# A change to a kernel

A Trainium2 kernel in Tile for eight cores. Each change is traced through the code before it is run; then its result is given, and at the end why.

## The inputs

From the reference program:

~~~python
kernel_name = 'mk_adaln_d1_jaxref_r4_8fd093'
~~~

The reference program's inputs, by name, type and shape, before any split over the cores:

~~~text
L0_attn_x: bfloat16 [4, 2048, 256]
L0_attn_Wq_down: bfloat16 [256, 1024]
L0_attn_Wk_down: bfloat16 [256, 1024]
L0_attn_Wv_down: bfloat16 [256, 1024]
L0_attn_Wq_up_c: bfloat16 [64, 8]
L0_attn_Wq_up_e: bfloat16 [64, 8]
L0_attn_Wk_up_c: bfloat16 [64, 8]
L0_attn_Wk_up_e: bfloat16 [64, 8]
L0_attn_Wv_up: bfloat16 [64, 16]
L0_attn_Wc: bfloat16 [256, 256]
L0_ffn_gate_w: bfloat16 [12, 256]
L0_ffn_expert_bias: bfloat16 [12]
L0_ffn_w1: bfloat16 [8, 512, 256]
L0_ffn_w2: bfloat16 [8, 256, 512]
L0_c: bfloat16 [4, 256]
L0_wmod: bfloat16 [256, 1536]
~~~

## The kernel

This version passes the check below. Parts that the changes do not touch are left out, as marked.

~~~python
import contextlib
import numpy as np
import ml_dtypes
import concourse.bass as bass
import concourse.tile as tile
from concourse import mybir
F32 = mybir.dt.float32
BF = mybir.dt.bfloat16
F16 = mybir.dt.float16
I32 = mybir.dt.int32
ACT = mybir.ActivationFunctionType
ALU = mybir.AluOpType
AX = mybir.AxisListType
PS = bass.MemoryType.PSUM
SHIFT = 45.0
DEN_MAX = 1e30
NSUB = 32
NP = "L0_attn_"
CH = [(0, 256), (256, 256), (512, 256), (768, 128), (896, 128)]
LAG = 6
DVE_BUDGET = [1200.0, 800.0, 750.0, 750.0, 750.0]
BUDGET = [1500.0, 750.0, 680.0, 680.0, 680.0]
GAP = "gap"
def input_shard_spec():
    e8 = ("core_a", "core_b", "hbm")
    return {
        "L0_attn_x": (("core_a", "core_b"), None, None),
        "L0_c": (("core_a", "core_b"), None),
        "L0_ffn_w1": (e8, None, None),
        "L0_ffn_w2": (e8, None, None),
    }
def _tables():
# ... lines 33 to 63 left out
    rep = lambda a: np.tile(a, (1, 4, 1)).astype(np.float16)
# ... lines 65 to 67 left out
def kernel(tc, ins, outs):
    nc = tc.nc
    out = outs[0]
    T = _tables()
    dram = {k: nc.inline_tensor(v, name="tab_" + k) for k, v in T.items()}
    par = nc.sync.snap(nc.sync.partition_id() % 2)
    PE, DVE, ACTE, POOL = nc.tensor, nc.vector, nc.scalar, nc.gpsimd
    def open_pools(st):
        e = st.enter_context
        return (e(tc.tile_pool(name="work", bufs=2)), e(tc.tile_pool(name="pt", bufs=8)),
                e(tc.tile_pool(name="aps", bufs=1, space=PS)), e(tc.tile_pool(name="mps", bufs=1, space=PS)))
    def open_s(st):
        return st.enter_context(tc.tile_pool(name="sps", bufs=2, space=PS))
    with contextlib.ExitStack() as es:
        es.enter_context(tc.manual_schedule())
        cp = es.enter_context(tc.tile_pool(name="const", bufs=1))
        es2 = contextlib.ExitStack()
        wp, pp, aps, mps = open_pools(es2)
        sps = None
        pend = []
        half = []
        tail = [False]
        rot = {"i": 0, "f": 0, "ffn": False}
        def bank(i, dt):
            return mps.tile([128, 512 if dt == F32 else 1024], dt, name=f"b{i}")
        def flush_pend():
            while pend:
                f, k = pend.pop(0)
                f(k)
        def mm_ps(dt=F32, hold=False):
            rot["i"] += 1
            i = rot["i"] % 3
            if rot.get(i) and pend:
                flush_pend()
            rot[i] = hold
            return bank(i, dt)
        def f1_ps():
            if tail[0]:
                return big_ps()
            return mm_ps(F32, True)
        def big_ps(dt=F32):
            if sps is None:
                return pps.tile([128, 512 if dt == F32 else 1024], dt, name="f")
            if not half:
                for t in (s_pair(), s_pair()):
                    half.append(t)
                half[:] = [t[:, k, :] for k in range(2) for t in half]
            half.append(half.pop(0))
            ps = half[-1]
            return ps if dt == F32 else ps.bitcast(dt)
        def s_pair():
            return sps.tile([128, 2, 512], F32, name="s")
        xin = ins[NP + "x"][0]
        xw = xin.rearrange("(w i two) c -> two i w c", two=2, i=64)
        X = cp.tile([128, 16, 256], BF, name="X")
        def load_x(a, b):
            nc.sync.dma_start(out=X[0:64, a:b, :], in_=xw[bass.ds(par, 1), :, a:b, :].squeeze(0))
            nc.sync.dma_start(out=X[64:128, a:b, :], in_=xw[bass.ds(1 - par, 1), :, a:b, :].squeeze(0))
        pro = contextlib.ExitStack()
        pps = pro.enter_context(tc.tile_pool(name="pps", bufs=4, space=PS))
        prp = pro.enter_context(tc.tile_pool(name="pro", bufs=1))
        load_x(0, 4)
        cT = cp.tile([128, 2], BF, name="cT")
        ACTE.dma_start(out=cT[:], in_=ins["L0_c"].rearrange("o (h p) -> p (o h)", p=128), allow_slow_non_contiguous=True)
        idb = cp.tile([128, 128], BF, name="idb")
        ACTE.dma_start(out=idb[:], in_=dram["idb"][:, :])
        wu = {}
        wd = {}
        wmod = cp.tile([128, 2, 1536], BF, name="wmod")
        wmv = ins["L0_wmod"].rearrange("(h p) l -> p h l", p=128)
        def load_wu(n, eng):
            d = 16 if n == "v_up" else 8
            wu[n] = prp.tile([128, d], BF, name="wu" + n)
            eng.dma_start(out=wu[n][0:64, :], in_=ins[f"{NP}W{n}"][:, :])
            eng.dma_start(out=wu[n][64:128, :], in_=ins[f"{NP}W{n}"][:, :])
        def load_wd(n):
            wd[n] = prp.tile([128, 2, 1024], BF, name="wd" + n)
            wv = ins[f"{NP}W{n}_down"].rearrange("(h p) l -> p h l", p=128)
            for a in ((0, 512) if n == "k" else (0,)):
                b = 512 if n == "k" else 1024
                nc.sync.dma_start(out=wd[n][:, :, a:a + b], in_=wv[:, :, a:a + b])
        load_wu("k_up_c", POOL)
        load_wu("k_up_e", POOL)
        load_wu("q_up_c", POOL)
        load_wu("q_up_e", POOL)
        load_wd("k")
        load_wd("q")
        nc.sync.dma_start(out=wmod[:, :, 0:512], in_=wmv[:, :, 0:512])
        idh = cp.tile([128, 128], F16, name="idh")
        nc.sync.dma_start(out=idh[:], in_=dram["idh"][:, :])
        tk = cp.tile([128, 2048], F16, name="tk")
        cq = cp.tile([128, 1024], F16, name="cq")
        sq = cp.tile([128, 1024], F16, name="sq")
        mask = cp.tile([128, 64], BF, name="mask")
        tri = cp.tile([128, NSUB], F32, name="tri")
        onec = cp.tile([128, 1], F32, name="onec")
        bsel = cp.tile([128, 4], F16, name="bsel")
        def load_tab(t, n, a, b):
            nc.sync.dma_start(out=t[:, a:b], in_=dram[n][bass.ds(par, 1), :, a:b].squeeze(0))
        nc.sync.dma_start(out=onec[:], in_=dram["onec"][:, :])
        nc.sync.dma_start(out=bsel[:], in_=dram["bsel"][:, :])
        load_tab(tk, "tk", 0, 512)
        load_tab(cq, "cq", 0, 256)
        load_tab(sq, "sq", 0, 256)
        load_wd("v")
        load_wu("v_up", nc.sync)
        nc.sync.dma_start(out=tri[:], in_=dram["tri"][:, :])
        load_tab(mask, "mask", 0, 64)
        load_x(4, 8)
        load_tab(tk, "tk", 512, 1024)
        load_tab(cq, "cq", 256, 512)
        load_tab(sq, "sq", 256, 512)
        w1n = cp.tile([128, 4, 256], BF, name="w1n")
        nc.sync.dma_start(out=w1n[:], in_=ins["L0_ffn_w1"][0].rearrange("(b p) c -> p b c", p=128))
        w2n = cp.tile([128, 2, 512], BF, name="w2n")
        nc.sync.dma_start(out=w2n[:], in_=ins["L0_ffn_w2"][0].rearrange("(b p) f -> p b f", p=128))
        nc.sync.dma_start(out=wmod[:, :, 512:1536], in_=wmv[:, :, 512:1536])
        load_x(8, 16)
        load_tab(tk, "tk", 1024, 2048)
        load_tab(cq, "cq", 512, 1024)
        load_tab(sq, "sq", 512, 1024)
        XO = cp.tile([128, 8, 256], BF, name="XO")
        nc.sync.dma_start(out=XO[:], in_=xin.rearrange("(j r two) c -> two r j c", two=2, r=128)[bass.ds(par, 1)].squeeze(0))
        wc = cp.tile([128, 2, 256], BF, name="wc")
        nc.sync.dma_start(out=wc[:], in_=ins[NP + "Wc"].rearrange("(h p) l -> p h l", p=128))
        gw = cp.tile([12, 256], BF, name="gw")
        nc.sync.dma_start(out=gw[:], in_=ins["L0_ffn_gate_w"][:, :])
        eb = cp.tile([128, 12], BF, name="eb")
        nc.sync.dma_start(out=eb[:], in_=ins["L0_ffn_expert_bias"][:].partition_broadcast(128))
        bd = {}
        spec = {"ka": (32, [(0, "k_up_c", 0), (8, "k_up_e", 0), (16, "k_up_e", 1)]),
                "qa": (32, [(0, "q_up_c", 0), (8, "q_up_e", 0), (16, "q_up_e", 0)]),
                "qb": (32, [(8, "q_up_e", 1), (16, "q_up_e", 1)]),
                "v": (16, [(0, "v_up", 0)])}
        for vn, (width, _) in spec.items():
            bd[vn] = prp.tile([128, 2 * width], F16, name="bd" + vn)
            POOL.memset(bd[vn][:], 0.0)
        def bd_fill(vn):
            width, parts = spec[vn]
            for hh in range(2):
                sl = slice(64 * hh, 64 * hh + 64)
                for (off, src, rot) in parts:
                    s = wu[src]
                    o = bd[vn][sl, hh * width + off:hh * width + off + s.shape[1]]
                    if not rot:
                        POOL.tensor_copy(out=o, in_=s[sl, :])
                    else:
                        ov = o.rearrange("p (i two) -> p i two", two=2)
                        sv = s[sl, :].rearrange("p (i two) -> p i two", two=2)
                        POOL.tensor_scalar(out=ov[:, :, 0], in0=sv[:, :, 1], scalar1=-1.0, scalar2=None, op0=ALU.mult)
                        POOL.tensor_copy(out=ov[:, :, 1], in_=sv[:, :, 0])
        for vn in ("ka", "qa", "qb"):
            bd_fill(vn)
        kblk = [cp.tile([128, 4 * NSUB], F16, name=f"kblk{g}") for g in range(4)]
        mzs = [cp.tile([128, 4, 128], F16, name=f"mz{i}") for i in range(2)]
        for m in mzs:
            POOL.memset(m[:], 0.0)
        bd_fill("v")
        zer = cp.tile([128, 272], BF, name="zer")
        POOL.memset(zer[:], 0.0)
        V = cp.tile([128, 16, 16, 17], BF, name="V")
        POOL.memset(V[:, :, :, 16:17], 1.0)
        th0 = wp.tile([128, 2], F32, name="th0")
        ACTE.activation(th0[:], cT[:], ACT.Tanh, scale=0.5)
        DVE.scalar_tensor_tensor(out=th0[:], in0=th0[:], scalar=1.0, in1=cT[:], op0=ALU.add, op1=ALU.mult)
        sc = cp.tile([128, 2], BF, name="sc")
        DVE.tensor_scalar(out=sc[:], in0=th0[:], scalar1=0.5, scalar2=None, op0=ALU.mult)
        modc = cp.tile([128, 4, 2], F32, name="modc")
        def mod_cols(ks, ms):
            ps = mm_ps()
            for k, m in zip(ks, ms):
                for h in range(2):
                    for kk in range(2):
                        PE.matmul(ps[:, 2 * k + h:2 * k + h + 1], wmod[:, kk, m * 256 + h * 128:m * 256 + h * 128 + 128], sc[:, kk:kk + 1], start=kk == 0, stop=kk == 1)
            k0 = ks[0]
            DVE.tensor_scalar(out=modc[:, k0, :], in0=ps[:, 2 * k0:2 * k0 + 2], scalar1=0.0, scalar2=None, op0=ALU.add)
            DVE.tensor_scalar(out=modc[:, k0 + 1, :], in0=ps[:, 2 * k0 + 2:2 * k0 + 4], scalar1=1.0, scalar2=None, op0=ALU.add)
        nhalf = cp.tile([128, 4], F32, name="nhalf")
        POOL.memset(nhalf[:], -0.5)
        def rsqrt(dst, src, n, eng=None):
            if eng is POOL:
                v = wp.tile([128, n], F32, name=f"rs_v{n}")
                POOL.tensor_scalar(out=v[:], in0=src, scalar1=1e-5, scalar2=None, op0=ALU.add)
                POOL.tensor_tensor(out=dst, in0=v[:], in1=nhalf[:, 0:n], op=ALU.pow)
                return
            v = wp.tile([128, n], F32, name=f"rs_v{n}")
            DVE.tensor_scalar(out=v[:], in0=src, scalar1=1e-5, scalar2=None, op0=ALU.add)
            y = wp.tile([128, n], I32, name=f"rs_y{n}")
            DVE.tensor_scalar(out=y[:], in0=v[:].bitcast(I32), scalar1=1, scalar2=None, op0=ALU.arith_shift_right)
            DVE.tensor_scalar(out=y[:], in0=y[:], scalar1=-1.0, scalar2=float(0x5F3759DF), op0=ALU.mult, op1=ALU.add)
            yf = y[:].bitcast(F32)
            t = wp.tile([128, n], F32, name=f"rs_t{n}")
            for it in range(2):
                o = dst if it == 1 else yf
                DVE.tensor_tensor(out=t[:], in0=yf, in1=yf, op=ALU.mult)
                DVE.scalar_tensor_tensor(out=t[:], in0=t[:], scalar=-0.5, in1=v[:], op0=ALU.mult, op1=ALU.mult)
                DVE.scalar_tensor_tensor(out=o, in0=t[:], scalar=1.5, in1=yf, op0=ALU.add, op1=ALU.mult)
        hT = cp.tile([128, 2, 16, 128], F16, name="hT")
        lnt = {}
        def ln_stats(a, b, eng=None):
            n = b - a
            st = wp.tile([128, n, 6], F32, name=f"st{n}")
            mv = wp.tile([128, n, 2], F32, name=f"mv{n}")
            for w in range(n):
                if w % 2 == 0:
                    yield (0, 680, "")
                DVE.bn_stats(out=st[:, w, :], in_=X[:, a + w, :])
            yield GAP
            for w in range(n):
                DVE.bn_aggr(out=mv[:, w, :], in_=st[:, w, :])
            rstd = wp.tile([128, n], F32, name=f"rstd{n}")
            rsqrt(rstd[:], mv[:, :, 1], n, eng or POOL)
            for w in range(n):
                lnt[a + w] = (mv[:, w, 0:1], rstd[:, w:w + 1])
            yield GAP
            yield GAP
        zt = {}
        def ln_z(i, eng=None):
            z = wp.tile([128, 256], F16, name="z", bufs=6)
            (eng or DVE).tensor_scalar(out=z[:], in0=X[:, i, :], scalar1=lnt[i][0], scalar2=lnt[i][1], op0=ALU.subtract, op1=ALU.mult)
            zt[i] = z
        def ln_t(a, ps):
            for w in range(4):
                for h in range(2):
                    PE.transpose(ps[:, h * 512 + w * 128:h * 512 + w * 128 + 128], zt[a + w][:, h * 128:h * 128 + 128], idh[:])
        def ln_h(a, h, ps, dve=False):
            if dve:
                DVE.tensor_scalar(out=hT[:, h, a:a + 4, :].rearrange("p a b -> p (a b)"), in0=ps[:, h * 512:h * 512 + 512], scalar1=modc[:, 1, h:h + 1], scalar2=modc[:, 0, h:h + 1], op0=ALU.mult, op1=ALU.add)
                return
            ACTE.activation(hT[:, h, a:a + 4, :].rearrange("p a b -> p (a b)"), ps[:, h * 512:h * 512 + 512], ACT.Identity, bias=modc[:, 0, h:h + 1], scale=modc[:, 1, h:h + 1])
        dT = {}
        def fold_t(n, eng_copy):
            dT[n] = prp.tile([128, 8, 256], F16, name="wdT" + n)
            for i in range(2):
                ps = big_ps(BF)
                for b in range(4):
                    for h in range(2):
                        PE.transpose(ps[:, b * 256 + h * 128:b * 256 + h * 128 + 128], wd[n][:, h, (4 * i + b) * 128:(4 * i + b) * 128 + 128], idb[:])
                eng_copy(out=dT[n][:, 4 * i:4 * i + 4, :].rearrange("p a b -> p (a b)"), in_=ps[:])
        weff = {}
        def fold_m(vn, n, eng_copy):
            width = spec[vn][0]
            weff[vn] = cp.tile([128, 2, 16 * width], F16, name="weff" + vn)
            for h in range(2):
                ps = big_ps()
                for b in range(8):
                    PE.matmul(ps[:, b * 2 * width:(b + 1) * 2 * width], dT[n][:, b, h * 128:h * 128 + 128], bd[vn][:], start=True, stop=True)
                eng_copy(out=weff[vn][:, h, :], in_=ps[:, 0:16 * width])
        act_copy = lambda out, in_: ACTE.copy(out, in_)
        dve_copy = lambda out, in_: DVE.tensor_copy(out=out, in_=in_)
        kT = [cp.tile([128, 16, 128], F16, name=f"kT{g}") for g in range(4)]
        qT = [cp.tile([128, 1024], F16, name=f"qT{g}") for g in range(4)]
        def k_proj(g, a, b):
            n = 128 * (b - a)
            ps = mm_ps()
            for h in range(2):
                PE.matmul(ps[:, 0:n], weff["ka"][:, h, g * 128:g * 128 + 128], hT[:, h, a:b, :], start=h == 0, stop=h == 1)
            DVE.scalar_tensor_tensor(out=kT[g][:, a:b, :].rearrange("p a b -> p (a b)"), in0=ps[:, 0:n], scalar=onec[:], in1=tk[:, 128 * a:128 * b], op0=ALU.add, op1=ALU.mult)
        def v_proj(w2):
            ps = mm_ps()
            for w in range(2):
                for h in range(2):
                    PE.matmul(ps[:, w * 256:w * 256 + 256], hT[:, h, 2 * w2 + w, :], weff["v"][:, h, :], start=h == 0, stop=h == 1)
            ACTE.copy(V[:, 2 * w2:2 * w2 + 2, :, 0:16], ps[:].rearrange("p (w h d) -> p w h d", w=2, h=16))
        def kblk_fill(g):
            POOL.tensor_tensor(out=kblk[g][:].rearrange("p (e k) -> p e k", e=4), in0=kT[g][:, 0, 0:NSUB].unsqueeze(1).to_broadcast([128, 4, NSUB]),
                               in1=bsel[:].unsqueeze(2).to_broadcast([128, 4, NSUB]), op=ALU.mult)
        mzi = [0]
        def q_steps(g, q0, w):
# ... lines 337 to 340 left out
            for h in range(2):
                PE.matmul(pa[:, 0:w], weff["qa"][:, h, g * 128:g * 128 + 128], hT[:, h, q0 // 64:(q0 + w) // 64, 0:64], start=h == 0, stop=h == 1)
            ta = wp.tile([128, 256], F16, name="ta")
            DVE.tensor_tensor(out=ta[:, 0:w], in0=pa[:, 0:w], in1=cq[:, cs], op=ALU.mult)
            yield (1.03 * w, 1.9 * w, "m")
            pb = mm_ps()
            for h in range(2):
                PE.matmul(pb[:, 0:w], weff["qb"][:, h, g * 128:g * 128 + 128], hT[:, h, q0 // 64:(q0 + w) // 64, 0:64], start=h == 0, stop=h == 1)
            tb = wp.tile([128, 256], F16, name="tb")
            DVE.tensor_tensor(out=tb[:, 0:w], in0=pb[:, 0:w], in1=sq[:, cs], op=ALU.mult)
            DVE.tensor_tensor(out=qT[g][:, cs], in0=ta[:, 0:w], in1=tb[:, 0:w], op=ALU.add)
            for _ in range(4):
                yield GAP
            yield (60 * nj, 300 + 180 * nj, "m")
            ps = mm_ps()
            for j in range(nj):
                PE.matmul(ps[:, j * 4 * NSUB:(j + 1) * 4 * NSUB], qT[g][:, q0 + 128 * j:q0 + 128 * j + 128], kblk[g][:], start=True, stop=True)
            mx = wp.tile([128, 4, 4], F32, name="mx")
            src = ps[:, 0:nj * 4 * NSUB].rearrange("p (j h k) -> p j h k", j=nj, h=4)
            if q0 == 0:
                tm = wp.tile([128, 4, NSUB], F32, name="tm")
                DVE.tensor_tensor(out=tm[:], in0=src[:, 0], in1=tri[:].unsqueeze(1).to_broadcast([128, 4, NSUB]), op=ALU.add)
                DVE.tensor_reduce(out=mx[:, 1:nj, :], in_=src[:, 1:nj], axis=AX.X, op=ALU.max)
                DVE.tensor_reduce(out=mx[:, 0, :], in_=tm[:], axis=AX.X, op=ALU.max)
            else:
                DVE.tensor_reduce(out=mx[:, 0:nj, :], in_=src, axis=AX.X, op=ALU.max)
            mz = mzs[mzi[0] % 2]
            mzi[0] += 1
            DVE.tensor_scalar(out=mz[:, 0:nj, :].rearrange("p j (h r) -> p j h r", r=32)[:, :, :, 24], in0=mx[:, 0:nj, :], scalar1=SHIFT, scalar2=-1.0, op0=ALU.add, op1=ALU.mult)
            for _ in range(4):
                yield GAP
            yield (60 * nj, 1.25 * w, "m")
            psr = mm_ps()
            for j in range(nj):
                PE.matmul(psr[:, j * 128:j * 128 + 128], mz[:, j, :], idh[:], start=True, stop=True)
            DVE.tensor_tensor(out=qT[g][:, cs], in0=qT[g][:, cs], in1=psr[:, 0:w], op=ALU.add)
        def prep(g, ka, kb, q0, w):
            for a in range(ka, kb, 4):
                b = min(a + 4, kb)
                yield (131 * (b - a), 165 * (b - a) + 0, "m")
                k_proj(g, a, b)
                if a == 0:
                    kblk_fill(g)
            yield from q_steps(g, q0, w)
        def drain(gen):
            for _ in gen:
                pass
        drain(ln_stats(0, 4, DVE))
        for i in range(4):
            ln_z(i)
        fold_t("k", act_copy)
        fold_t("q", act_copy)
        mod_cols((0, 1), (0, 1))
        pz = mm_ps(F16)
        ln_t(0, pz)
        fold_m("ka", "k", dve_copy)
        for h in range(2):
            ln_h(0, h, pz, True)
        fold_m("qa", "q", act_copy)
        fold_m("qb", "q", act_copy)
        first = [prep(g, 0, 4, 0, 256) for g in range(4)]
        def adv(g):
            r = GAP
            while r == GAP:
                r = next(first[g], None)
            while r is not None and r != GAP:
                r = next(first[g], None)
        adv(0)
        adv(1)
        fold_t("v", act_copy)
        adv(0)
        adv(0)
        adv(2)
        fold_m("v", "v", act_copy)
        adv(1)
        adv(1)
        for w2 in range(2):
            v_proj(w2)
        WO = cp.tile([128, 2048], BF, name="WO")
        WT = cp.tile([128, 8, 2048], BF, name="WT")
        w1T = WT[:, :, 0:1024].rearrange("p e (h f) -> p e h f", h=2)
        w2T = WT[:, :, 1024:2048].rearrange("p e (b d) -> p e b d", b=4)
        pro.close()
        sps = open_s(es2)
        def expert_t():
            yield (550, 0, "m")
            ps = mm_ps(BF)
            for h in range(2):
                for b in range(4):
                    PE.transpose(ps[:, h * 512 + b * 128:h * 512 + b * 128 + 128], w1n[:, b, h * 128:h * 128 + 128], idb[:])
            act_copy(WO[:, 0:1024], ps[:])
            yield GAP
            yield (550, 0, "m")
            ps = mm_ps(BF)
            for b in range(4):
                for h in range(2):
                    PE.transpose(ps[:, b * 256 + h * 128:b * 256 + h * 128 + 128], w2n[:, h, b * 128:b * 128 + 128], idb[:])
            act_copy(WO[:, 1024:2048], ps[:])
            for p in range(4):
# ... lines 440 to 447 left out
        scb = cp.tile([128, 2, 128], BF, name="scb")
# ... lines 449 to 451 left out
        def consts():
# ... lines 453 to 455 left out
            def gate_bc(m, nm):
                ps = mm_ps()
                for kk in range(2):
                    PE.matmul(ps[:, 0:256], scb[:, kk, :], wmod[:, kk, m * 256:m * 256 + 256], start=kk == 0, stop=kk == 1)
                v = wp.tile([128, 256], F32, name="gab", bufs=1)
                ACTE.copy(v[:], ps[:, 0:256])
                s = wp.tile([128, 256], F32, name="gsg", bufs=1)
                g = cp.tile([128, 256], F32, name=nm)
# ... lines 464 to 471 left out
            gbh = cp.tile([128, 256], BF, name="gbh")
            POOL.tensor_scalar(out=gbh[:], in0=cst["gb"][:], scalar1=0.5, scalar2=None, op0=ALU.mult)
            dg = cp.tile([128, 2, 256], F16, name="dg")
# ... lines 475 to 481 left out
            wcg = cp.tile([128, 2, 256], F16, name="wcg")
# ... lines 483 to 486 left out
            gwT = cp.tile([128, 2, 12], F16, name="gwT")
            ps = mm_ps(BF)
            for h in range(2):
                PE.transpose(ps[:, h * 16:h * 16 + 12], gw[:, h * 128:h * 128 + 128], idb[0:12, 0:12])
            DVE.tensor_copy(out=gwT[:], in_=ps[:, 0:32].rearrange("p (h d) -> p h d", h=2)[:, :, 0:12])
            cst["gwT"] = gwT
            cst["gbh"] = gbh
        def scale_w2():
            for e in range(8):
                POOL.tensor_tensor(out=w2T[:, e], in0=w2T[:, e], in1=cst["gbh"][:].unsqueeze(1).to_broadcast([128, 4, 256]), op=ALU.mult)
                yield GAP
                yield GAP
# ... lines 499 to 513 left out
        def v_late(a, b):
            for w2 in range(a // 2, b // 2):
                yield (530, 0, "m")
                v_proj(w2)
        y = cp.tile([128, 8, 256], F16, name="y")
# ... lines 519 to 535 left out
        units = []
        for c in range(len(CH)):
            bl = bins_of(c)
            for g in range(4):
                for bi in range(0, len(bl), 2):
                    two = bl[bi:bi + 2]
                    sup = dict(c=c, g=g, segs=[s for b in two for s in b])
                    for pr in range(2):
                        o = 0
                        for k, b in enumerate(two):
                            units.append(dict(c=c, g=g, segs=b, pr=pr, sup=sup if pr + k == 0 else None, of=sup, o=o, late=2 * pr + k >= 2 * len(two) - 2, first=bi + pr + k == 0, last=bi + k == len(bl) - 1 and pr == 1))
                            o += sum(s[2] for s in b)
        start = {}
        for i, u in enumerate(units):
            start.setdefault((u["c"], u["g"]), i)
        def emit_s(u):
            sup = u["sup"]
            if sup is None:
                return
            g = sup["g"]
            half.clear()
            ss = [s_pair() for _ in range(2)]
            o = 0
            for kb, q0, w in sup["segs"]:
                for e in range(4):
                    rw = slice(32 * e, 32 * e + 32)
                    PE.matmul(ss[e // 2][:, e % 2, o:o + w], kT[g][rw, kb, :], qT[g][rw, q0:q0 + w], start=True, stop=True, skip_group_check=True)
                o += w
            sup["P"] = []
            for s in ss:
                P = pp.tile([128, 2, 512], BF, name="P")
                ACTE.activation(P[:, :, 0:o], s[:, :, 0:o], ACT.Exp)
                sup["P"].append(P)
        def emit_mask(u):
            P = u["of"]["P"][u["pr"]]
            o = u["o"]
            for kb, q0, w in u["segs"]:
                if kb * 64 >= CH[u["c"]][0]:
                    DVE.tensor_tensor(out=P[:, :, o:o + 64], in0=P[:, :, o:o + 64], in1=mask[:].unsqueeze(1).to_broadcast([128, 2, 64]), op=ALU.min)
                o += w
        accs = {}
        rc = cp.tile([128, 8, 16, 1], F32, name="rc")
        def emit_pv(u):
            c, g = u["c"], u["g"]
            Q0, W = CH[c]
            nj = W // 128
            if u["first"]:
                acc = accs[0] = aps.tile([128, 4, 4, 17], F32, name="acc")
                n = nj * 68
                PE.matmul(acc[:].rearrange("p a b c -> p (a b c)")[:, 0:n], zer[:, 0:128], zer[:, 0:n], start=True, stop=False, skip_group_check=True)
            acc = accs[0]
            P = u["of"]["P"][u["pr"]]
            o = u["o"]
            for kb, q0, w in u["segs"]:
                q = q0 - Q0
                e0 = q + w
                while q < e0:
                    n = 128 - q % 128
                    for e in range(2):
                        hd = 2 * u["pr"] + e
                        oo = o + q - (q0 - Q0)
                        PE.matmul(acc[q % 128:q % 128 + n, q // 128, hd, :], P[:, e, oo:oo + n], V[:, kb, 4 * g + hd, :],
                                  start=False, stop=False, skip_group_check=True)
                    q += n
                o += w
            if u["last"]:
                r = rc[:, Q0 // 128:Q0 // 128 + nj, 4 * g:4 * g + 4]
                DVE.reciprocal(r, acc[:, 0:nj, :, 16:17])
                DVE.tensor_tensor(out=y[:, Q0 // 128:Q0 // 128 + nj, 64 * g:64 * g + 64].rearrange("p j (h d) -> p j h d", h=4), in0=acc[:, 0:nj, :, 0:16],
                                  in1=r.to_broadcast([128, nj, 4, 16]), op=ALU.mult)
        ff = {}
        def gaps(c):
            if c < len(CH) - 1:
                yield GAP
                yield GAP
        def pre(c):
            q0, w = CH[c]
            nj = w // 128
            J = q0 // 128
            rot["ffn"] = True
            x1 = fp.tile([128, 2, 256], F32, name="x1", bufs=2)[:, 0:nj]
            yT = fp.tile([128, 2, 256], F16, name="yT")[:, :, 0:w]
            yield (120 * nj, 300 * nj, "m")
            ps = mm_ps(F16)
            for j in range(nj):
                for h in range(2):
                    PE.transpose(ps[:, h * 512 + j * 128:h * 512 + j * 128 + 128], y[:, J + j, h * 128:h * 128 + 128], idh[:])
            DVE.tensor_copy(out=yT, in_=ps[:].rearrange("p (h n) -> p h n", h=2)[:, :, 0:w])
            yield from gaps(c)
            yield from gaps(c)
            st = fp.tile([128, 4, 6], F32, name="st2")
            mv = fp.tile([128, 4, 2], F32, name="mv2")
            n2 = min(2, nj)
            for j2 in range((nj + 1) // 2):
                if c == len(CH) - 1:
                    warm = mm_ps()
                    for _ in range(6):
                        PE.matmul(warm[:, 0:272], zer[:, 0:128], zer[:], start=True, stop=True)
                yield (270 * n2, 680 * n2, "m")
                ps = mm_ps()
                for jj in range(n2):
                    j = 2 * j2 + jj
                    for h in range(2):
                        PE.matmul(ps[:, jj * 256:jj * 256 + 256], yT[:, h, j * 128:j * 128 + 128], cst["wcg"][:, h, :], start=h == 0, stop=h == 1)
                DVE.tensor_tensor(out=x1[:, 2 * j2:2 * j2 + n2, :], in0=ps[:, 0:256 * n2].rearrange("p (a b) -> p a b", a=n2), in1=XO[:, J + 2 * j2:J + 2 * j2 + n2, :], op=ALU.add)
                for jj in range(n2):
                    DVE.bn_stats(out=st[:, 2 * j2 + jj, :], in_=x1[:, 2 * j2 + jj, :])
            yield from gaps(c)
            for j in range(nj):
                DVE.bn_aggr(out=mv[:, j, :], in_=st[:, j, :])
            rstd = fp.tile([128, 4], F32, name="rstd2")
            rsqrt(rstd[:, 0:nj], mv[:, 0:nj, 1], nj, POOL if c else DVE)
            yield from gaps(c)
            yield from gaps(c)
            z2 = fp.tile([128, 2, 256], F16, name="z2")
# ... lines 651 to 656 left out
            if c == len(CH) - 1:
                warm = mm_ps()
                for _ in range(14):
                    PE.matmul(warm[:, 0:272], zer[:, 0:128], zer[:], start=True, stop=True)
            h2T = fp.tile([128, 2, 256], F16, name="h2T", bufs=2)
            yield (120 * nj, 150 + 2.4 * w, "m")
            ps = mm_ps(F16)
            for j in range(nj):
                for h in range(2):
                    PE.transpose(ps[:, h * 512 + j * 128:h * 512 + j * 128 + 128], z2[:, j, h * 128:h * 128 + 128], idh[:])
            for h in range(2):
                DVE.tensor_scalar(out=h2T[:, h, 0:w], in0=ps[:, h * 512:h * 512 + w], scalar1=modc[:, 3, h:h + 1], scalar2=modc[:, 2, h:h + 1], op0=ALU.mult, op1=ALU.add)
            yield from gaps(c)
            yield from gaps(c)
            gt = fp.tile([128, 4, 12], F32, name="gt", bufs=2)[:, 0:nj]
            wz = fp.tile([128, 4], F32, name="wz", bufs=2)
            R = fp.tile([128, 2, 256], BF, name="R", bufs=2)[:, 0:nj]
# ... lines 674 to 676 left out
            for j in range(nj):
                for h in range(2):
                    PE.matmul(ps[:, j * 12:j * 12 + 12], h2T[:, h, j * 128:j * 128 + 128], cst["gwT"][:, h, :], start=h == 0, stop=h == 1)
            sh = [128, nj, 12]
            lg = fp.tile([128, 4, 12], F32, name="lg")[:, 0:nj]
            DVE.tensor_tensor(out=lg, in0=ps[:, 0:12 * nj].rearrange("p (a b) -> p a b", a=nj), in1=eb[:].unsqueeze(1).to_broadcast(sh), op=ALU.add)
            t8 = fp.tile([128, 4, 8], F32, name="t8")
            for j in range(nj):
                DVE.max(out=t8[:, j, :], in_=lg[:, j, :])
            gv = fp.tile([128, 4, 12], F32, name="gv")[:, 0:nj]
            mk = fp.tile([128, 4, 12], F32, name="mk")[:, 0:nj]
# ... lines 688 to 693 left out
            if c == len(CH) - 1:
                df = fp.tile([128, 1], F32, name="df")
# ... lines 696 to 707 left out
            sm = fp.tile([128, 4], F32, name="sm")[:, 0:nj]
# ... lines 709 to 713 left out
        def main(c):
            q0, w = CH[c]
            nj = w // 128
            J = q0 // 128
# ... lines 718 to 723 left out
            def second(e, j2):
                ps = mm_ps()
                for jj in range(n2):
                    j = n2 * j2 + jj
                    if e == 8:
                        for h in range(2):
                            PE.matmul(ps[:, jj * 256:jj * 256 + 256], h2T[:, h, j * 128:j * 128 + 128], cst["dg"][:, h, :], start=h == 0, stop=h == 1)
                    else:
                        for b in range(4):
                            PE.matmul(ps[:, jj * 256:jj * 256 + 256], hid[e][:, b, j * 128:j * 128 + 128], w2T[:, e, b, :], start=b == 0, stop=b == 3)
                for jj in range(n2):
                    j = n2 * j2 + jj
                    g = wz[:, j:j + 1] if e == 8 else gt[:, j, e:e + 1]
                    DVE.scalar_tensor_tensor(out=R[:, j, :] if e == 7 else x1[:, j, :], in0=ps[:, jj * 256:jj * 256 + 256], scalar=g, in1=x1[:, j, :], op0=ALU.mult, op1=ALU.add)
            def act_half(k):
                if k not in cur:
                    return
                e, b0, ps = cur.pop(k)
                if c == len(CH) - 1:
                    ACTE.activation(hid[e][:, b0:b0 + nb, :].rearrange("p b n -> p (b n)"), ps, ACT.Silu)
                    return
                t = fp.tile([128, 512], F16, name="tht", bufs=3)
                ACTE.activation(t[:], ps, ACT.Tanh, scale=0.5)
                DVE.scalar_tensor_tensor(out=hid[e][:, b0:b0 + nb, :].rearrange("p b n -> p (b n)"), in0=t[:], scalar=1.0, in1=ps, op0=ALU.add, op1=ALU.mult)
            todo = [(8, j2) for j2 in range(nj // n2)]
            for k, (e, b0) in enumerate(steps):
                if b0 == 0 and e >= 3:
                    while any(t[0] == 8 or t[0] <= e - 3 for t in todo):
                        if ff.get("gate", -1) < c:
# ... lines 753 to 758 left out
                if b0 == 0:
                    hid[e] = fp.tile([128, 1024], F16, name="hid", bufs=4)[:, 0:4 * w]
                    hid[e] = hid[e].rearrange("p (b n) -> p b n", b=4)
                ps = f1_ps()
                for b in range(nb):
                    for h in range(2):
                        PE.matmul(ps[:, b * w:b * w + w], w1T[:, e, h, (b0 + b) * 128:(b0 + b) * 128 + 128], h2T[:, h, 0:w], start=h == 0, stop=h == 1)
                cur[k] = (e, b0, ps[:, 0:512])
                pend.append((act_half, k))
                if tail[0] and k >= 1:
                    act_half(k - 1)
                if k >= 3 and steps[k - 3][1] + nb == 4:
                    todo += [(steps[k - 3][0], j2) for j2 in range(nj // n2)]
                if todo and k >= 2 and ff.get("gate", -1) >= c:
                    t = todo.pop(0)
                    yield (n2 * (526 if t[0] < 8 else 263), n2 * 330, "m")
# ... lines 775 to 786 left out
        def gather(c, R, J, a, n):
            every = gp.tile([128, 8, 512], BF, name="every")[:, :, 0:n * 256]
# ... lines 789 to 792 left out
            def flush():
                ov = out.rearrange("b (j r two) c -> two j r b c", two=2, r=128)
                ev = every.rearrange("p (b two) (j d) -> p two j b d", two=2, j=n)
                for j in range(n):
                    for t in range(2):
                        eng = nc.sync if (c < len(CH) - 1 or t == 0) else ACTE
                        eng.dma_start(out=ov[t, J + a + j], in_=ev[:, t, j])
            flushes.append((now[0] + 30, flush))
        gathers = []
        def poll(force=False):
            while flushes and (force or flushes[0][0] <= now[0]):
                flushes.pop(0)[1]()
                if gathers and not flushes:
                    gather(*gathers.pop(0))
            if gathers and not flushes:
                gather(*gathers.pop(0))
                if force:
                    poll(True)
        flushes = []
        now = [0]
        fpool = {}
        class Lazy:
            def __init__(self, n):
                self.n = n
            def tile(self, *a, **k):
                if self.n not in fpool:
                    fpool[self.n] = es2.enter_context(tc.tile_pool(name=self.n, bufs=1))
                return fpool[self.n].tile(*a, **k)
        fp, gp = Lazy("ffn"), Lazy("gat")
        def chain(*gens):
            for gn in gens:
                yield from gn
        S0 = start
        NU = len(units)
        at = lambda n: (lambda i: i >= n)
        D = 8
        done = set()
        aft = lambda n, *names: (lambda i: i >= n and all(x in done for x in names))
        even, odd = [], []
        for c, (q0, lead) in enumerate(((0, 99), (256, 24), (512, 32), (768, 32))):
            for g in range(4):
                if (c, g) in ((0, 0), (0, 1)):
                    continue
                gen = (lambda g=g: first[g]) if c == 0 else (lambda g=g, q0=q0: prep(g, q0 // 64, q0 // 64 + 4, q0, 256))
                (odd if g % 2 else even).append([gen, aft(S0[c, g] - lead, *([] if c == 0 else ["ln%d" % c])), S0[c, g] - (4 if c == 0 else D)])
        late = []
        for c in (1, 2, 3):
            w = 4 * c
            late.append([lambda w=w, c=c: chain(ln_late(w), mark("ln%d" % c)), aft(S0[c, 0] - (72 if c != 2 else 56)), S0[c, 0] - (12 if c == 1 else 30)])
            late.append([lambda w=w: v_late(w, w + 4), aft(S0[c, 0] - (8 if c == 1 else 30)), S0[c, 0]])
        misc = [
            [expert_t, aft(1), S0[1, 2]],
            [scale_w2, aft(0, "cst"), S0[3, 0]],
        ]
        misc2 = [[lambda: chain(consts(), mark("cst")), aft(12), S0[1, 2]]]
        def mark(n):
            done.add(n)
            yield GAP
        LAST = len(CH) - 1
        pres = [[(lambda c=c: pre(c)), aft(S0[c + 1, 0] + LAG + 2 if c < LAST else NU + LAG, "cst"), 10 ** 5] for c in range(LAST + 1)]
        mains = [[(lambda c=c: main(c)), (lambda i, c=c: ff.get("pre", -1) >= c), 10 ** 5] for c in range(LAST + 1)]
        streams = [late, even, odd, misc, misc2, mains, pres]
        used = [0]
        def peek(st, i):
            while st:
                j = st[0]
                if len(j) == 3:
                    if not j[1](i):
                        return None
                    j.append(j[0]())
                    j.append(next(j[3], None))
                if j[4] is not None:
                    return j[4]
                st.pop(0)
            return None
        def grant(st):
            j = st[0]
            j[4] = next(j[3], None)
        credit = dcredit = 0.0
        pvq = []
        for i in range(NU + LAG):
            now[0] = i
            flush_pend()
            if i < NU:
                for st_ in streams:
                    while st_ and st_[0][2] <= i:
                        if peek(st_, 10 ** 6) is not None:
                            grant(st_)
                emit_s(units[i])
            if 3 <= i <= NU + 2:
                emit_mask(units[i - 3])
            if i >= LAG:
                pvq.append(units[i - LAG])
            if pvq and not (len(pvq) <= 3 and pvq[0]["first"] and i > LAG and i < NU):
                while pvq:
                    emit_pv(pvq.pop(0))
            uu = units[min(i, NU - 1)]
            b = BUDGET[uu["c"]] * sum(t[2] for t in uu["segs"]) / 512
            credit = min(credit + b, 1000)
            dcredit = min(dcredit + DVE_BUDGET[uu["c"]], 1.5 * DVE_BUDGET[uu["c"]])
            m = 0
            tot = 0
            lim = 1 if rot["ffn"] else 2
            go = True
            blocked = set()
            while go:
                go = False
                for si, st_ in enumerate(streams):
                    if si in blocked or credit <= 0 or dcredit <= 0:
                        continue
                    r = peek(st_, i)
                    if r is None:
                        blocked.add(si)
                    elif r == GAP:
                        grant(st_)
                        blocked.add(si)
                    elif credit < 0.4 * r[0] or (r[2] == "m" and tot >= 2) or (r[2] == "f" and not uu["late"]):
                        continue
                    else:
                        if r[2] == "m":
                            m += 1
                            tot += 1
                        elif r[2] == "f":
                            m = 0
                        credit -= r[0]
                        dcredit -= r[1]
                        grant(st_)
                        go = True
            poll()
        flush_pend()
        tail[0] = True
        rmin = cp.tile([128, 1], F32, name="rmin")
        DVE.tensor_reduce(out=rmin[:], in_=rc[:].rearrange("p a b c -> p (a b c)"), axis=AX.X, op=ALU.min)
        unsafe = cp.tile([128, 2], BF, name="unsafe")
        DVE.tensor_scalar(out=unsafe[:], in0=rmin[:].to_broadcast([128, 2]), scalar1=DEN_MAX ** -1, scalar2=None, op0=ALU.is_lt)
        unsafe8 = cp.tile([128, 8, 2], BF, name="unsafe8")
        def spread():
            with tc.collective(replica_groups=[list(range(8))], shared_outs=[unsafe8[:]], sems=1) as cc:
                (recv,) = cc.sems
                inc = cc.remote_dma_broadcast_einops(unsafe8[:], unsafe[:], remote_sem=recv, repeat="R p f -> S p R f")
                cc.wait_inc(recv, inc, acquire=[unsafe8[:]])
        flag = cp.tile([1, 1], I32, name="flag")
        def flag_sum():
            ps = mm_ps()
            PE.matmul(ps[0:1, 0:16], V[:, 0, 0, 16:17], unsafe8[:].rearrange("p a b -> p (a b)"), start=True, stop=True)
            DVE.tensor_reduce(out=flag[:], in_=ps[0:1, 0:16], axis=AX.X, op=ALU.max)
        dum = wp.tile([128, 2], F32, name="th0")
        ACTE.activation(dum[:], cT[:], ACT.Silu)
        late_steps = 0
        while any(streams):
            now[0] += 1
            if ff.get("gate", -1) == LAST:
                late_steps += 1
                if late_steps == 2:
                    spread()
                if late_steps == 8:
                    flag_sum()
            for st_ in streams:
                for _ in range(2):
                    if peek(st_, 10 ** 4) is not None:
                        grant(st_)
            if ff.get("gate", -1) == LAST:
                poll()
        for k in range(late_steps + 1, 9):
            {2: spread, 8: flag_sum}.get(k, lambda: None)()
        poll(True)
        def redo():
            mq = fp.tile([128, 2, 256], F32, name="x1", bufs=2)
            for e in range(2):
                nc.sync.dma_start(out=mq[:, e, :], in_=dram["maskq"][bass.ds(par, 1)].squeeze(0))
            ms = fp.tile([128, 2, 256], F32, name="x1", bufs=2)
            for g in range(4):
                for j in range(8):
                    qb = fp.tile([128, 2, 256], F16, name="z2")[:].rearrange("p a (b n) -> p (a b) n", b=2)
                    POOL.tensor_tensor(out=qb, in0=qT[g][:, 128 * j:128 * j + 128].unsqueeze(1).to_broadcast([128, 4, 128]), in1=bsel[:].unsqueeze(2).to_broadcast([128, 4, 128]), op=ALU.mult)
                    pm = wp.tile([128, 4, NSUB], F32, name="tm")
                    for k in range(j + 1):
                        for e in range(0, 4, 2):
                            ps = mm_ps()
                            for i in range(2):
                                PE.matmul(ps[:, 256 * i:256 * i + 256], qb[:, e + i, :], kT[g][:, 2 * k:2 * k + 2, :], start=True, stop=True)
                            sv = ps[:].rearrange("p (a b) -> p a b", a=2)
                            if k == j:
# ... lines 976 to 978 left out
                    mx = wp.tile([128, 4, 4], F32, name="mx")
# ... lines 980 to 982 left out
                    psr = mm_ps()
                    PE.matmul(psr[:, 0:128], mz[:, 0, :], idh[:], start=True, stop=True)
                    cs = slice(128 * j, 128 * j + 128)
                    DVE.tensor_tensor(out=qT[g][:, cs], in0=qT[g][:, cs], in1=psr[:, 0:128], op=ALU.add)
# ... lines 987 to 1000 left out
        with tc.If(bad > 0):
            es2 = contextlib.ExitStack()
            wp, pp, aps, mps = open_pools(es2)
            sps = open_s(es2)
            redo()
            es2.close()
~~~

## The check

Each version is built for the chip and then run in the instruction-level simulator with its race detector on. The run must end, and the outputs must be finite and agree with the reference within bounds. A version can fail by a data race, a semaphore race, a deadlock, NaN or inf, wrong values, a read of memory that it has not written, or a refusal by the build. The simulator fills memory that was never written with NaN and refuses most reads of bytes that still belong to an earlier tile. Tile gives a tile its slot at its first write; tiles of one tag take their slots in the order in which the code first writes them, while other ready work may be reordered; a deadlock over slots is found when the kernel is built.

## Change 1, to the kernel above

~~~diff
--- before.py
+++ after.py
@@ -126,6 +126,8 @@
         pro = contextlib.ExitStack()
         pps = pro.enter_context(tc.tile_pool(name="pps", bufs=4, space=PS))
         prp = pro.enter_context(tc.tile_pool(name="pro", bufs=1))
+        zer = cp.tile([128, 272], BF, name="zer")
+        DVE.memset(zer[:], 0.0)
         load_x(0, 4)
         cT = cp.tile([128, 2], BF, name="cT")
         ACTE.dma_start(out=cT[:], in_=ins["L0_c"].rearrange("o (h p) -> p (o h)", p=128), allow_slow_non_contiguous=True)
@@ -223,8 +225,6 @@
         for m in mzs:
             POOL.memset(m[:], 0.0)
         bd_fill("v")
-        zer = cp.tile([128, 272], BF, name="zer")
-        POOL.memset(zer[:], 0.0)
         V = cp.tile([128, 16, 16, 17], BF, name="V")
         POOL.memset(V[:, :, :, 16:17], 1.0)
         th0 = wp.tile([128, 2], F32, name="th0")
@@ -385,6 +385,9 @@
         def drain(gen):
             for _ in gen:
                 pass
+        warm = big_ps()
+        for _ in range(20):
+            PE.matmul(warm[:, 0:272], zer[:, 0:128], zer[:], start=True, stop=True)
         drain(ln_stats(0, 4, DVE))
         for i in range(4):
             ln_z(i)
@@ -580,9 +583,10 @@
             Q0, W = CH[c]
             nj = W // 128
             if u["first"]:
-                acc = accs[0] = aps.tile([128, 4, 4, 17], F32, name="acc")
+                bank_ = accs[1] = aps.tile([128, 512], F32, name="acc")
+                acc = accs[0] = bank_[:, 0:272].rearrange("p (a b c) -> p a b c", a=4, b=4)
                 n = nj * 68
-                PE.matmul(acc[:].rearrange("p a b c -> p (a b c)")[:, 0:n], zer[:, 0:128], zer[:, 0:n], start=True, stop=False, skip_group_check=True)
+                PE.matmul(bank_[:, 0:n], zer[:, 0:128], zer[:, 0:n], start=True, stop=False, skip_group_check=True)
             acc = accs[0]
             P = u["of"]["P"][u["pr"]]
             o = u["o"]
@@ -919,6 +923,9 @@
                         grant(st_)
                         go = True
             poll()
+            if i >= LAG and i < S0[1, 1]:
+                for _ in range(2):
+                    PE.matmul(accs[1][:, 272:512], zer[:, 0:128], zer[:, 0:240], start=True, stop=True, skip_group_check=True)
         flush_pend()
         tail[0] = True
         rmin = cp.tile([128, 1], F32, name="rmin")
~~~

### Trace

**Step 1. The hunks in order.**
1. `zer` and its memset move up, just after the `pps` and `prp` pools open. The engine changes from POOL to DVE. Const pool, tag `zer`, 272 BF columns.
2. The old `zer` lines are removed from between `bd_fill("v")` and `V`.
3. `warm = big_ps()` plus 20 matmuls from `zer` are added before the first `drain`. Tag `f` in `pps`, columns 0:272 of one bank.
4. In `emit_pv`, the tag `acc` tile becomes `[128, 512]` F32. `acc` is a view of its columns 0:272, and `accs[1]` keeps the whole bank.
5. In the unit loop, two matmuls per trip with `start=True` go into `accs[1][:, 272:512]`, for `LAG <= i < S0[1, 1]`.

**Step 2. Who writes `zer` before its readers?** `DVE.memset(zer[:], 0.0)` comes first in code order, before the warm-up matmuls, the `acc` zeroing matmul and the warm matmuls of `pre`. The tile covers 272 columns. The reads are 0:128, 0:272, 0:n (n at most 136, since nj is at most 2) and 0:240, all inside. Tile tracks the write-to-read dependency from DVE to PE. The size and pool are unchanged, so there is no space growth. Is a DVE memset of BF in SBUF legal? VectorE has memset and writes SBUF. The next DVE instruction that matters, `bn_stats` on `X`, shares nothing with it. POOL loses one instruction whose only result was `zer`, and no explicit wait went with it. Closed by the memset line itself.

**Step 3. The 20 warm-up matmuls.** At that point `sps` is `None`, so `big_ps()` returns `pps.tile([128, 512], F32, name="f")`. The pool has 4 slots; the bank count is 1 (`aps`) + 3 (`mps`) + 4 (`pps`) = 8, which matches the 8 banks. The first trip writes 272 columns with `start=True, stop=True`, and so does trip 20; each overwrites. Nothing reads the tile. Can it pin a slot? Its release depends only on its accessors, all of them PE matmuls that wait for nothing but `zer`. The two `fold_t` calls take four `f` tiles, the last of which reuses the warm slot after those matmuls finish. No cycle. The local name `warm` in `pre` is a separate variable. Closed.

**Step 4. The `acc` tile shape.** Before: 4·4·17·4 = 1088 bytes, padded to one bank. Now: 512·4 = 2048 bytes, exactly one bank. `bank_[:, 0:272].rearrange("p (a b c) -> p a b c", a=4, b=4)` gives c = 17, so the indices `acc[q % 128:..., q // 128, hd, :]` and `acc[:, 0:nj, :, 16:17]` hit the same columns as before. The zeroing matmul `bank_[:, 0:n]` writes n = nj·68 columns as before: 136 for nj = 2. Equivalent.

**Step 5. Does `accs[1]` exist, and is it live, at the first new matmul?** At i = 6 = LAG, `pvq` gets `units[0]`. The hold condition needs `i > LAG`, so it is false and `emit_pv(units[0])` runs. Its `first` is true, so `accs[1]` is set before the new lines run in that trip. Later, when a new group's first unit is held until four are queued, `accs[1]` still names the old tile. With `bufs=1` the new tile takes the slot at its first write, the zeroing matmul, which comes later in code. So the late warm matmuls write a tile that still owns its slot. No use after release.

**Step 6. Do the new matmuls collide with DVE's reads of the bank?** At `u["last"]`, DVE runs `reciprocal` and `tensor_tensor` on `acc`, and PE then writes columns 272:512 of the same bank. The columns are disjoint but the bank and quadrants are the same. The accesses are to one tile, and Tile serializes a same-bank pair on two engines within a tensor. Closed for a conflict.

**Step 7. What does `start=True` do to the partial sums in columns 0:272?** The zeroing matmul uses `start=True, stop=False`; every later PV matmul uses `start=False`. So the sums rely on the written bits of those columns staying set across units. The Trainium skill's PSUM page states that a matmul with the first flag clears the bits of the whole 2 KiB bank over the quadrants it writes, whichever columns it names, and leaves the data. The next matmul without the flag overwrites where the bit is clear. It says this raises no error. The new matmul has `zer[:, 0:128]` stationary, so 128 output partitions: all four quadrants. So after each trip's pair, the bits of columns 0:272 are all clear. `skip_group_check=True` means the group check does not object.

**Step 8. Is anything accumulated across a trip boundary into the same columns?** If each column were written in one unit only, overwriting a zero would be harmless. `bins_of` is partly left out, but printed lines bound it. `emit_s` packs up to two bins into `ss[...][:, e % 2, o:o + w]`, 512 wide, so a pair totals at most 512. For c = 0, `prep(g, 0, 4, 0, 256)` makes four key blocks for 256 queries; the diagonal mask test `kb * 64 >= CH[c][0]` fits causal widths of 256, 192, 128 and 64, or 640 in all. That exceeds one pair of bins, so a group (0, g) spans at least three bins. With three bins the units are bin 0 and bin 1 for pr = 0, bin 0 and bin 1 for pr = 1, then bin 2 for each pr. Heads `2 * pr + e` are repeated over bins, so the same columns receive several units.

**Step 9. The first trips by hand, g = 0.**
- i = 6: `units[0]` zeroes columns 0:136 and adds its PV products for heads 0 and 1. Bits are set. Then two warm matmuls clear every bit.
- i = 7: `units[1]` has `first` false, so it is not held. It is bin 1, pr = 0, the same heads. Its first PV matmul onto each column finds the bit clear and overwrites. The sum of bin 0 for those queries is gone, denominator column 16 included. The warm pair clears the bits again.
- Middle trip: for g = 1 the first unit is held until four are queued, so those four accumulate within one trip. Then bin 2 arrives after a warm pair and overwrites.
- Last: the warm pairs stop at i = `S0[1, 1]`, by which point the c = 0 groups and part of (1, 0) are affected.

**Step 10. Finite or not?** An overwritten element holds a later block's numerator and denominator from the same PV matmul, so the ratio remains an average over a subset of keys. An own key stays visible in a diagonal block, and `SHIFT` of 45 leaves the exponentials representable. So `reciprocal` is expected to stay finite, and the flag for `unsafe` needs a denominator above 1e30, which lost terms do not cause. The result is a finite, wrong attention output in the rows of `CH[0]`, feeding `x1`, the gate and the experts.

**Step 11. Weighing.** Steps 2 to 6 close. The one fault is the bit clearing of steps 7 to 9. It does not depend on schedule, since PE runs its matmuls in program order. The forecast is finite outputs that differ from the reference, most for the first 256 queries of each core. The remaining doubt is the size of the error against the bounds.

Verdict before the run: it gives wrong values (chance of passing: 5 in 100).

### Result

The version produced NaN or inf.

~~~text
concourse.bass_interp.WorkerFailure: Worker process crashed during simulation: 1 (exit code 1), 4 (exit code 1), 5 (exit code 1), 7 (exit code 1)
Worker 1 raised bass_rust.NonfiniteError: rc_568 has 16 nonfinite elements, 0.09765625%
(The other workers' errors are in this exception's `raised`, and on stderr.)
~~~

## Trying a fix

Steps 7 to 9 found it: the `start=True` pair on `accs[1][:, 272:512]` clears the bits under `acc`. Worker 1's 16 nonfinite elements in `rc_568` are 16/16384, or 0.09765625%: likely from a denominator left zero when an underflowed block overwrote the sum. The pair must keep the bits.

~~~diff
--- before.py
+++ after.py
@@ -926,5 +926,5 @@
             if i >= LAG and i < S0[1, 1]:
                 for _ in range(2):
-                    PE.matmul(accs[1][:, 272:512], zer[:, 0:128], zer[:, 0:240], start=True, stop=True, skip_group_check=True)
+                    PE.matmul(accs[1][:, 272:512], zer[:, 0:128], zer[:, 0:240], start=False, stop=False, skip_group_check=True)
         flush_pend()
         tail[0] = True
~~~

Without the start flag the pair clears nothing, so columns 0:272 keep accumulating. The group's zeroing matmul clears the whole bank's bits over all 128 partitions, so the first write to 272:512 overwrites with zeros and later ones add zero; unwritten NaN is never added. Tile sizes and order stay as they were. The remaining risk is a second fault hidden behind the crash, judged small. Chance of passing: 93 in 100.

The patched version passed the check.

The pass confirms that `start=False` on the pair ends both the lost sums and the nonfinite values (simulator only; not run on a chip). The patch cures the fault and gives up nothing: both filler matmuls stay in `accs[1][:, 272:512]`. That an underflowed block caused the nonfinite values stays likely, since the scores are not printed. Another place to mend: fillers in a `mm_ps()` tile, as `pre` does, would leave the bank of `acc` alone.

## Why change 1 failed

The deciding rule is on the Trainium skill's PSUM page: the first flag clears the written bits of the whole 2 KiB bank in the quadrants written, and a later matmul without the flag overwrites there. Before the change, the zeroing matmul was the only one with that flag in this bank during an open group.

On a chip the measured bit clearing would lose the same sums, so a run there is harmed too (not run).

The trace in hindsight. Steps 7 to 9 reached the cause, and their counts hold: 640 columns against 512, hence at least three bins.

Step 10 went wrong: "`SHIFT` of 45 leaves the exponentials representable. So `reciprocal` is expected to stay finite". `SHIFT` moves every exponent down by 45, and nothing printed bounds how far a score lies below `mx`. The maximum is taken over `kT[g][:, 0, 0:NSUB]`, so only key block 0 guarantees a term of about exp(-45); steps 8 and 9 had just shown earlier blocks being lost. A visible own key is no floor. With the other scores some 42 or more below the maximum, the denominator can become zero or too small for a finite reciprocal. The step checked overflow against `DEN_MAX` and passed over a denominator near zero.

Step 10 also limits the damage to the rows of `CH[0]`, though step 9 includes part of (1, 0). Step 11 carries the error on and leaves only the size of the error in doubt. The spread of the scores is not printed, so wrong values alone could not be excluded, but inf was an outcome to weigh.

To carry over. When filler matmuls are put into the bank of an open accumulation, check whether any carries the first flag, since it clears the bits of the whole bank in the quadrants it writes, whichever columns it names. If partial sums are lost, ask which term kept a later divisor away from zero.
